# A change to a kernel

A Trainium2 kernel in Tile. Each change is traced through the code before it is run; then its result is given, and at the end why.

## The reference

~~~python
import numpy as np
import jax
import jax.numpy as jnp
def _softmax(x, axis=-1):
    return jax.nn.softmax(x, axis=axis)
def _gelu(x):
    return jax.nn.gelu(x, approximate=True)
def _silu(x):
    return jax.nn.silu(x)
def _sigmoid(x):
    return jax.nn.sigmoid(x)
def _layernorm(x, axis=-1, eps=1e-05):
    m = jnp.mean(x, axis=axis, keepdims=True)
    v = jnp.var(x, axis=axis, keepdims=True)
    return (x - m) / jnp.sqrt(v + eps)
def _scatter_add(tgt, idx, src, axis=0):
    return tgt.at[idx].add(src)
def _segment_sum(src, seg, n):
    return jax.ops.segment_sum(src, seg, n)
kernel_name = 'mk_prb_d1_jaxref_r2_e63069'
def setup_inputs(seed: int=0):
    np.random.seed(seed)
    _w = jnp.asarray
    def _L0_attn_setup():
        import jax, jax.numpy as jnp
        import numpy as np
        B, N, DM, H = (1, 1024, 512, 16)
        CURV = 1.0
        key = jax.random.key(seed)
        ks = jax.random.split(key, 5)
        s = 1.0 / np.sqrt(DM)
        x = jax.random.normal(ks[0], (B, N, DM), dtype=jnp.float32)
        Wq = jax.random.uniform(ks[1], (DM, DM), jnp.float32, -s, s)
        Wk = jax.random.uniform(ks[2], (DM, DM), jnp.float32, -s, s)
        Wv = jax.random.uniform(ks[3], (DM, DM), jnp.float32, -s, s)
        Wo = jax.random.uniform(ks[4], (DM, DM), jnp.float32, -s, s)
        return {'x': x, 'Wq': Wq, 'Wk': Wk, 'Wv': Wv, 'Wo': Wo}
    _L0_attn_in = _L0_attn_setup()
    def _L0_ffn_setup():
        import jax, jax.numpy as jnp
        import numpy as np
        INT4_QMAX = 7.0
        def simulate_quantize_int4(w):
            scale = jnp.max(jnp.abs(w)) / INT4_QMAX
            q = jnp.clip(jnp.round(w / scale), -8.0, 7.0)
            return q * scale
        key = jax.random.key(seed)
        k_x, k_w, k_bias, k_a, k_b = jax.random.split(key, 5)
        d_in, features, rank = (512, 512, 16)
        x = jax.random.normal(k_x, (4, 4096, d_in), dtype=jnp.float32)
        kernel = jax.random.normal(k_w, (d_in, features), dtype=jnp.float32)
        bias = jax.random.normal(k_bias, (features,), dtype=jnp.float32)
        a = jax.random.normal(k_a, (d_in, rank), dtype=jnp.float32) * (1.0 / np.sqrt(d_in))
        b = jax.random.normal(k_b, (rank, features), dtype=jnp.float32) * 0.01
        return {'x': x, 'kernel': kernel, 'bias': bias, 'a': a, 'b': b}
    _L0_ffn_in = _L0_ffn_setup()
    _d = {'L0_attn_x': _L0_attn_in['x'], 'L0_attn_Wq': _L0_attn_in['Wq'], 'L0_attn_Wk': _L0_attn_in['Wk'], 'L0_attn_Wv': _L0_attn_in['Wv'], 'L0_attn_Wo': _L0_attn_in['Wo'], 'L0_ffn_kernel': _L0_ffn_in['kernel'], 'L0_ffn_bias': _L0_ffn_in['bias'], 'L0_ffn_a': _L0_ffn_in['a'], 'L0_ffn_b': _L0_ffn_in['b']}
    _x0 = _d['L0_attn_x']
    _d['L0_attn_x'] = jax.random.normal(jax.random.fold_in(jax.random.key(seed), 1), (8, 1024, 512), dtype=_x0.dtype)
    del _x0
    return _d
def reference(L0_attn_x, L0_attn_Wq, L0_attn_Wk, L0_attn_Wv, L0_attn_Wo, L0_ffn_kernel, L0_ffn_bias, L0_ffn_a, L0_ffn_b):
    def _L0_attn_ref(x, Wq, Wk, Wv, Wo):
        import jax, jax.numpy as jnp
        import numpy as np
        B, N, DM, H = (1, 1024, 512, 16)
        CURV = 1.0
        b, n, d = x.shape
        hd = d // H
        def split_heads(t):
            return t.reshape(b, n, H, hd).transpose(0, 2, 1, 3)
        q = split_heads(x @ Wq.T)
        k = split_heads(x @ Wk.T)
        v = split_heads(x @ Wv.T)
        q_norm_sq = jnp.sum(q * q, axis=-1, keepdims=True)
        k_norm_sq = jnp.sum(k * k, axis=-1)[:, :, None, :]
        qk = jnp.einsum('bhnd,bhmd->bhnm', q, k)
        diff_sq = jnp.maximum(q_norm_sq + k_norm_sq - 2.0 * qk, 0.0)
        denom = jnp.maximum((1.0 - CURV * q_norm_sq) * (1.0 - CURV * k_norm_sq), 1e-06)
        cosh_arg = jnp.maximum(1.0 + 2.0 * CURV * diff_sq / denom, 1.0)
        distance = jnp.where(cosh_arg > 1.0, jnp.arccosh(jnp.maximum(cosh_arg, 1.0 + 1e-12)), 0.0)
        attn = jax.nn.softmax(-distance, axis=-1)
        out = jnp.einsum('bhnm,bhmd->bhnd', attn, v)
        out = out.transpose(0, 2, 1, 3).reshape(b, n, d)
        return out @ Wo.T
    def _L0_ffn_ref(x, kernel, bias, a, b):
        import jax, jax.numpy as jnp
        import numpy as np
        INT4_QMAX = 7.0
        def simulate_quantize_int4(w):
            scale = jnp.max(jnp.abs(w)) / INT4_QMAX
            q = jnp.clip(jnp.round(w / scale), -8.0, 7.0)
            return q * scale
        w = simulate_quantize_int4(kernel)
        y = jnp.einsum('bsd,df->bsf', x, w) + bias
        lora = jnp.einsum('bsr,rf->bsf', jnp.einsum('bsd,dr->bsr', x, a), b)
        return y + lora
    x = L0_attn_x
    xn = _layernorm(x, axis=-1)
    x = x + _L0_attn_ref(xn, L0_attn_Wq, L0_attn_Wk, L0_attn_Wv, L0_attn_Wo) + _L0_ffn_ref(xn, L0_ffn_kernel, L0_ffn_bias, L0_ffn_a, L0_ffn_b)
    return x
_drawn_inputs = setup_inputs
def setup_inputs(seed=0):
    import zlib
    import numpy as np
    out = dict(_drawn_inputs(seed))
    spreads = {}
    factors = {'L0_attn_Wq': 8.0,
     'L0_attn_Wk': 8.0,
     'L0_attn_Wv': 8.0,
     'L0_attn_Wo': 8.0,
     'L0_ffn_a': 8.0,
     'L0_ffn_b': 8.0}
    for name, (base, spread) in spreads.items():
        noise = np.random.default_rng([zlib.crc32(name.encode()), seed]).standard_normal(out[name].shape)
        drawn = base * np.exp(spread * noise) if base else spread * noise
        out[name] = jnp.asarray(drawn.astype(out[name].dtype))
    for name, factor in factors.items():
        out[name] = (out[name] * factor).astype(out[name].dtype)
    return out
~~~

## The kernel

This version passes the check below. Parts that the changes do not touch are left out, as marked.

~~~python
import concourse.bass as bass
import concourse.tile as tile
from collections import deque
from concourse import mybir
from concourse._compat import with_exitstack
from concourse.masks import make_identity
F32 = mybir.dt.float32
F32R = mybir.dt.float32r
AF = mybir.ActivationFunctionType
ALU = mybir.AluOpType
AX = mybir.AxisListType
P = 128
HD = 32
N = 1024
HALF = 512
KT = 8
D = 512
DC = 4
LN_EPS = 1e-5
ROUND = 12582912.0
# ... lines 21 to 26 stand in the diff
class Fast:
    def __init__(self, ctx, tc, x, WqT, WkT, WvT, WoT, Wf, bias, laT, lb, out, least):
        self.tc, self.nc = tc, tc.nc
        self.x, self.out, self.least = x, out, least
        self.W = dict(q=WqT, k=WkT, v=WvT, o=WoT, f=Wf)
        self.bias, self.laT, self.lb = bias, laT, lb
        self.B = x.shape[0] // N
        self.const = ctx.enter_context(tc.tile_pool(name="const", bufs=1))
        self.pool = ctx.enter_context(tc.tile_pool(name="work", bufs=1))
        self.dram = ctx.enter_context(tc.tile_pool(name="dram", bufs=2, space=bass.MemoryType.DRAM))
# ... lines 37 to 45 stand in the diff
    def m(self, shape):
        self.uid += 1
        tag = "m"
        if self.prologue:
            self.flip = (self.flip + 1) % 4
            if self.flip:
                return self.ps.tile([P, 2 * HALF], F32, tag="psc", name=f"mp_{self.uid}", bufs=3)[
# ... lines 53 to 61 stand in the diff
        make_identity(nc, self.ident)
# ... lines 63 to 69 stand in the diff
            c = self.const.tile([P, 1], F32, tag=name, name=name)
            nc.gpsimd.memset(c, value)
            return c
        self.b_zero = constant(0.0, "b_zero")
        self.b_one = constant(1.0, "b_one")
        self.b_m1 = constant(-1.0, "b_m1")
        self.b_eps = constant(LN_EPS, "b_eps")
        self.fg = self.const.tile([64, 4], F32, tag="fg", name="fg")
        for rows, values in ((slice(0, 32), (0.0, 2.0, 2.0, 0.0)), (slice(32, 64), (1.0, 0.0, 0.0, 1.0))):
            for i, v in enumerate(values):
                nc.gpsimd.memset(self.fg[rows, i : i + 1], v)
        self.norm_min = self.const.tile([64, P], F32, tag="norm_min", name="norm_min")
        nc.gpsimd.memset(self.norm_min, 3e38)
    def split_weight(self, which, scratch, layout):
        nc = self.nc
        w = self.t([P, DC, D], "opq", 2)
        hi = self.t([P, DC, D], "opk", 2)
        src = self.W[which].rearrange("(c p) o -> p c o", p=P)
        for c in range(DC):
            nc.scalar.dma_start(w[:, c, :], src[:, c, :])
        if which == "f":
            self.quantise(w)
        nc.scalar.activation(r_(hi), w, AF.Copy)
        nc.vector.tensor_tensor(r_(w), w, hi, ALU.subtract)
        for i, part in enumerate((hi, w)):
            layout(scratch, i, part)
    def quantise(self, wf):
# ... lines 97 to 103 left out
        row = self.m([1, P])
# ... lines 105 to 109 left out
        scale = self.t([P, 1], "q_scale")
# ... lines 111 to 120 left out
        for c in range(DC):
            ab = self.m([P, D])
            nc.tensor.matmul(ab, la[:, c * P : (c + 1) * P], lb, start=True, stop=True)
            nc.vector.scalar_tensor_tensor(wf[:, c, :], wf[:, c, :], scale, ab, ALU.mult, ALU.add)
    def weights_qk(self):
        nc, dram = self.nc, self.dram
        self.wqk_d = dram.tile([DC, P, 2, 2, DC, P], F32, tag="wqk_d", name="wqk_d", bufs=1)
        for i, which in enumerate("qk"):
            def layout(d, j, part, i=i):
                for g in range(DC):
                    nc.sync.dma_start(d[g, :, i, j, :, :], part[:, :, g * P : (g + 1) * P])
            self.split_weight(which, self.wqk_d, layout)
    def weights_v(self):
        nc, dram = self.nc, self.dram
        self.wv_d = dram.tile([2, P, 2, DC, 2 * P], F32, tag="wv_d", name="wv_d", bufs=1)
        def layout(d, j, part):
            for h in range(2):
                nc.sync.dma_start(d[h, :, j, :, :], part[:, :, h * 2 * P : (h + 1) * 2 * P])
        self.split_weight("v", self.wv_d, layout)
    def weights_big(self):
        nc, dram = self.nc, self.dram
        self.big_d = {}
        for which in "fo":
            self.big_d[which] = dram.tile([P, 2, DC, D], F32, tag=f"w{which}_d", name=f"w{which}_d", bufs=1)
            def layout(d, j, part):
# ... lines 146 to 164 stand in the diff
    def passes(self, po, lhs, rhs, last=True):
        nc = self.nc
        n = 0
        for c in range(DC):
            for i, j in ((0, 0), (0, 1), (1, 0)):
                nc.tensor.matmul(po, r_(lhs(i, c)), r_(rhs(j, c)), start=(n == 0), stop=(last and n == 11))
# ... lines 171 to 181 stand in the diff
        xts = [self.xin[b, t] for t in (2 * k, 2 * k + 1)]
        for j, xt in enumerate(xts):
            stats = self.t([P, nc.vector.BN_STATS_DIM], "stats", 2)
            nc.vector.bn_stats(stats, xt)
# ... lines 186 to 194 stand in the diff
        nc.vector.tensor_scalar(nt, nt, -0.5, 1.5, ALU.mult, ALU.add)
        nc.vector.tensor_tensor(rs, rs, nt, ALU.mult)
# ... lines 197 to 204 stand in the diff
            self.xnT = self.t([P, 2, DC, N], "xnT")
        xnT = self.xnT
        xt = self.xin.pop((b, t))
        ptr = self.m([P, DC * P])
        for c in range(DC):
            nc.tensor.transpose(ptr[:, c * P : (c + 1) * P], xt[:, c * P : (c + 1) * P], self.ident)
            yield 0.11
# ... lines 212 to 218 stand in the diff
        nc.scalar.copy(r_(hi), src)
# ... lines 220 to 330 stand in the diff
        nc = self.nc
# ... lines 332 to 347 stand in the diff
        for k in range(2):
            part = vs[:, k * P : (k + 1) * P]
# ... lines 350 to 359 stand in the diff
                nc.tensor.matmul(
                    pv[hf * 64 : (hf + 1) * 64, i : i + 1],
                    vs[:, i * 64 : (i + 1) * 64],
                    self.ones[:, 0:1],
                    start=True,
                    stop=True,
                )
                yield 0.16
        yield None
# ... lines 369 to 389 stand in the diff
        yield T_MM
        n = 0
        for c in range(DC):
            for i, j in ((0, 0), (0, 1), (1, 0)):
                nc.tensor.matmul(po, r_(xnT[:, i, c, toks]), r_(big[:, j, c, :]), start=False, stop=(n == 11))
                n += 1
                yield T_MM
# ... lines 397 to 421 stand in the diff
            yield T_MM
# ... lines 423 to 431 stand in the diff
        opq, opk = self.ops[pair]
        psc = self.ps.tile([P, N], F32, tag="psc", name=f"psc_{i}", bufs=3)
        for hf in range(2):
            cols = slice(hf * HALF, (hf + 1) * HALF)
            nc.tensor.matmul(
# ... lines 437 to 466 stand in the diff
        if kt == 0:
            self.pav[pair] = self.ps.tile([P, HALF], F32, tag="pav", name=f"pav_{pair}", bufs=1)
        pav = self.pav[pair]
        v = self.v[b, g // 2][g % 2]
        for hf in range(2):
            for hh in range(2):
                q = hf * 2 + hh
                c0 = pr * 64 + hh * HD
                nc.tensor.matmul(
                    pav[q * HD : (q + 1) * HD, :],
                    v[:, kt, c0 : c0 + HD],
                    self.w[pair * 16 + kt * 2 + hh][:, hf * HALF : (hf + 1) * HALF],
                    start=(kt == 0),
                    stop=(kt == KT - 1),
                )
    def den_item(self, pair, part):
        nc = self.nc
        pd = self.m([P, HALF])
        for k in range(2):
            for hf in range(2):
                for hh in range(2):
                    q = hf * 2 + hh
                    ws = self.ws[pair, part * 2 + k, hh]
                    nc.tensor.matmul(
                        pd[q * HD : (q + 1) * HD, :],
                        self.ones[:, 0:HD],
                        ws[:, hf * HALF : (hf + 1) * HALF],
                        start=(k == 0),
                        stop=(k == 1),
                    )
                    yield 0.235
        yield None
        ds = self.t([P, HALF], "ds", 2)
        nc.scalar.copy(ds, pd)
# ... lines 501 to 558 stand in the diff
            items.append((b0, due, cost, f, args))
        for b in range(B):
            s = b * S
# ... lines 562 to 596 stand in the diff
        def drain(gen):
            for c in gen:
                if c is None:
                    self.now += 1
# ... lines 601 to 654 stand in the diff
                if due <= i + 160:
# ... lines 656 to 666 stand in the diff
                    if it[3] == self.den_item:
                        urgent = None
                c = next(cur, "end")
# ... lines 670 to 682 stand in the diff
        nc.sync.dma_start(row, mn)
        one = self.t([1, 1], "mn1")
        nc.vector.tensor_reduce(one, row, AX.X, ALU.min)
        nc.vector.tensor_scalar(one, one, NORM_LEAST, None, ALU.is_ge)
        nc.sync.dma_start(self.least, one)
@with_exitstack
def fast_block(ctx, tc, *args):
    Fast(ctx, tc, *args).run()
def kernel(**inputs):
    import numpy as np
    import concourse.bacc as bacc
    from concourse.bass_utils import run_bass_kernel_spmd
    x = np.asarray(inputs["L0_attn_x"])
    B, N_, D_ = x.shape
    def transposed(name):
        return np.ascontiguousarray(np.asarray(inputs[name]).T)
    arrays = {
        "x": np.ascontiguousarray(x.reshape(B * N_, D_)),
# ... lines 701 to 705 left out
        "bias": np.ascontiguousarray(inputs["L0_ffn_bias"]).reshape(1, D_),
# ... lines 707 to 710 left out
    args = [
        nc.dram_tensor(f"in_{n}", a.shape, mybir.dt.from_np(a.dtype), kind="ExternalInput").ap()
        for n, a in arrays.items()
    ]
    args.append(nc.dram_tensor("out_0", (B * N_, D_), F32, kind="ExternalOutput").ap())
    args.append(nc.dram_tensor("least", (1, 1), F32).ap())
# ... lines 717 to 729 left out
~~~

## The check

Each version is built for the chip and then run in the instruction-level simulator with its race detector on. The run must end, and the outputs must be finite and agree with the reference within bounds. A version can fail by a data race, a semaphore race, a deadlock, NaN or inf, wrong values, a read of memory that it has not written, or a refusal by the build. The simulator fills memory that was never written with NaN and refuses most reads of bytes that still belong to an earlier tile. Tile gives a tile its slot at its first write; tiles of one tag take their slots in the order in which the code first writes them, while other ready work may be reordered; a deadlock over slots is found when the kernel is built.

## Change 1, to the kernel above

~~~diff
--- before.py
+++ after.py
@@ -21,6 +21,9 @@
 SQRT_SET = 3
 KR = 102
 NORM_LEAST = 16.0
+CAP = 2.4
+LAG = 6
+W = 11
 T_MM = 0.216
 def r_(ap):
     return ap.bitcast(F32R)
@@ -37,9 +40,10 @@
         self.ps = ctx.enter_context(tc.tile_pool(name="ps", bufs=1, space=bass.MemoryType.PSUM))
         self.uid = 0
         self.events = {}
-        self.now = -1000
+        self.now = -200
         self.prologue = True
         self.flip = 0
+        self.stalls = 0
     def t(self, shape, tag, bufs=1, pool=None):
         self.uid += 1
         return (pool or self.pool).tile(shape, F32, tag=tag, name=f"{tag}_{self.uid}", bufs=bufs)
@@ -53,9 +57,12 @@
                     : shape[0], : shape[1]
                 ]
         return self.ps.tile(shape, F32, tag=tag, name=f"m_{self.uid}", bufs=1)
+    def after(self, steps, f, *args):
+        self.events.setdefault(max(self.now + steps, self.now + 1), []).append((f, args))
     def at(self, step, f, *args):
-        assert step > self.now, (step, self.now)
-        self.events.setdefault(step, []).append((f, args))
+        self.after(step - self.now, f, *args)
+    def dma(self, steps, dst, src):
+        self.after(steps, lambda: self.nc.sync.dma_start(dst, src))
     def setup(self):
         nc = self.nc
         self.ident = self.const.tile([P, P], F32, tag="ident", name="ident")
@@ -63,7 +70,7 @@
         self.head_sum = self.const.tile([P, HD], F32, tag="head_sum", name="head_sum")
         nc.gpsimd.memset(self.head_sum, 0.0)
         for h in range(4):
-            nc.gpsimd.memset(self.head_sum[h * HD : (h + 1) * HD, h : h + 1], 1.0)
+            nc.gpsimd.memset(self.head_sum[h * HD : (h + 1) * HD, 8 * h : 8 * h + 1], 1.0)
         self.ones = self.const.tile([P, P], F32, tag="ones", name="ones")
         nc.gpsimd.memset(self.ones, 1.0)
         def constant(value, name):
@@ -146,19 +153,21 @@
                 nc.sync.dma_start(d[:, j, :, :], part)
             self.split_weight(which, self.big_d[which], layout)
         self.bias2 = self.const.tile([2, D], F32, tag="bias2", name="bias2")
-        b0 = self.t([1, D], "row", 6)
-        b1 = self.t([1, D], "row", 6)
+        b0 = self.t([1, D], "row", 3)
+        b1 = self.t([1, D], "row", 3)
         nc.scalar.dma_start(b0, self.bias)
         nc.vector.tensor_copy(r_(b1), b0)
         nc.vector.tensor_tensor(r_(b0), b0, b1, ALU.subtract)
         nc.sync.dma_start(self.bias2[0:1, :], b1)
         nc.sync.dma_start(self.bias2[1:2, :], b0)
-    def load_wqk(self, g):
-        self.wqk = self.t([P, 2, 2, DC, P], "wqk")
-        self.nc.sync.dma_start(self.wqk, self.wqk_d[g])
-    def load_wv(self, h):
-        self.wv = self.t([P, 2, DC, 2 * P], "wv")
-        self.nc.sync.dma_start(self.wv, self.wv_d[h])
+    def load_w(self, kind, n):
+        w = self.t([P, 2 * 2 * DC * P], "wst")
+        if kind == "qk":
+            self.wqk = w.rearrange("p (w i c o) -> p w i c o", w=2, i=2, c=DC)
+            self.nc.sync.dma_start(self.wqk, self.wqk_d[n])
+        else:
+            self.wv = w.rearrange("p (i c o) -> p i c o", i=2, c=DC)
+            self.nc.sync.dma_start(self.wv, self.wv_d[n])
     def load_big(self, which):
         self.big = self.t([P, 2, DC, D], "big")
         self.nc.sync.dma_start(self.big, self.big_d[which])
@@ -171,11 +180,14 @@
                 n += 1
                 yield
     def ln_load(self, b, k):
-        for t in (2 * k, 2 * k + 1):
-            xt = self.t([P, D], "row", 6)
-            r0 = b * N + t * P
-            self.nc.sync.dma_start(xt, self.x[r0 : r0 + P, :])
-            self.xin[b, t] = xt
+        xt = self.t([P, 2, D], "row", 3)
+        self.nc.sync.dma_start(xt, self.tokens(self.x, b, 2 * k))
+        for j in range(2):
+            self.xin[b, 2 * k + j] = xt[:, j, :]
+    @staticmethod
+    def tokens(ap, b, t):
+        r0 = b * N + t * P
+        return ap[r0 : r0 + 2 * P, :].rearrange("(t p) d -> p t d", p=P)
     def ln_stats(self, b, k):
         nc = self.nc
         mv = self.t([P, 2, 2], "mv", 2)
@@ -186,9 +198,14 @@
             nc.vector.bn_aggr(mv[:, j, :], stats)
         rs = self.t([P, 2], "rs", 2)
         ve = self.t([P, 2], "ve", 2)
+        nc.vector.tensor_scalar(ve, mv[:, :, 1], LN_EPS, None, ALU.add)
+        self.after(1, self.ln_root, b, k, mv, rs, ve, xts)
+    def ln_root(self, b, k, mv, rs, ve, xts):
+        self.nc.scalar.activation(rs, ve, AF.Sqrt)
+        self.after(1, self.ln_apply, b, k, mv, rs, ve, xts)
+    def ln_apply(self, b, k, mv, rs, ve, xts):
+        nc = self.nc
         nt = self.t([P, 2], "nt_", 2)
-        nc.vector.tensor_scalar(ve, mv[:, :, 1], LN_EPS, None, ALU.add)
-        nc.scalar.activation(rs, ve, AF.Sqrt, bias=self.b_zero)
         nc.vector.reciprocal(rs, rs)
         nc.vector.tensor_tensor(nt, rs, rs, ALU.mult)
         nc.vector.tensor_tensor(nt, nt, ve, ALU.mult)
@@ -197,8 +214,16 @@
         for j, xt in enumerate(xts):
             nc.vector.tensor_scalar(xt, xt, mv[:, j, 0:1], rs[:, j : j + 1], ALU.subtract, ALU.mult)
         self.normed |= {(b, 2 * k), (b, 2 * k + 1)}
+    def ln_start(self, b):
+        for k in range(2):
+            self.ln_load(b, k)
+            self.after(3 + k, self.ln_stats, b, k)
+        yield 0.0
     def ln_item(self, b, t):
         nc = self.nc
+        if t == 0 and b:
+            self.ln_load(b, 2)
+            self.after(2, self.ln_stats, b, 2)
         while (b, t) not in self.normed:
             yield None
         if t == 0:
@@ -212,7 +237,7 @@
         yield None
         if t == 1:
             self.ln_load(b, 3)
-            self.at(self.now + 2, self.ln_stats, b, 3)
+            self.after(2, self.ln_stats, b, 3)
         src = ptr.rearrange("p (c j) -> p c j", c=DC)
         hi = xnT[:, 0, :, t * P : (t + 1) * P]
         lo = xnT[:, 1, :, t * P : (t + 1) * P]
@@ -220,111 +245,114 @@
         nc.vector.tensor_tensor(r_(lo), src, hi, ALU.subtract)
     def project_item(self, b, g, w, hf):
         nc = self.nc
+        while self.chains < b * DC + g:
+            yield None
         if w == 0 and hf == 0:
             self.raw = [self.t([P, N], f"raw{i}") for i in range(2)]
-            self.n2 = self.t([64, N], "hi")
-            self.sq = {}
+            self.sq = [self.t([P, N], "w", W) for _ in range(2)]
         raw, wqk, xnT = self.raw, self.wqk, self.xnT
         pp = self.m([P, HALF])
         cols = slice(hf * HALF, (hf + 1) * HALF)
         for _ in self.passes(pp, lambda i, c: wqk[:, w, i, c, :], lambda i, c: xnT[:, i, c, cols]):
             yield T_MM
         if w == 1 and hf == 1:
-            bg = b * DC + g + 1
-            if bg < self.B * DC:
-                self.load_wqk(bg % DC)
+            if g in (0, 2):
+                self.load_w("v", g // 2)
+            elif g == 1 or b + 1 < self.B:
+                self.load_w("qk", (g + 1) % DC)
         yield None
-        sq = self.t([P, HALF], "sq", 2)
-        self.sq[w] = sq
-        nc.scalar.activation(sq, pp, AF.Square, bias=self.b_zero)
+        nc.scalar.activation(self.sq[w][:, cols], pp, AF.Square)
         nc.vector.tensor_scalar(raw[w][:, cols], pp, 1.0 if w else -2.0, None, ALU.mult)
-    def square_sums_item(self, b, g, hf):
-        nc = self.nc
-        sq, n2 = self.sq, self.n2
-        pn = self.m([64, HALF])
+    def square_sums_item(self, b, g):
+        nc = self.nc
+        pn = self.m([P, HALF])
+        for hf in range(2):
+            for w in range(2):
+                q = w * 2 + hf
+                nc.tensor.matmul(
+                    pn[q * HD : (q + 1) * HD, :],
+                    self.head_sum,
+                    self.sq[w][:, hf * HALF : (hf + 1) * HALF],
+                    start=True,
+                    stop=True,
+                )
+                yield 0.235
+        yield None
+        n2 = self.t([P, HALF], "w", W)
+        nc.scalar.copy(n2, pn)
+        self.after(1, self.norm_rows, dict(raw=self.raw, n2=n2, bg=(b, g)))
+    def norm_rows(self, st):
+        nq = self.dram.tile([2, 4, 2, HALF], F32, tag="nq", name=f"nq_{self.now}", bufs=2)
         for w in range(2):
-            nc.tensor.matmul(pn[w * HD : (w + 1) * HD, :], self.head_sum, sq[w], start=True, stop=True)
-            yield 0.46
-        yield None
-        nc.vector.tensor_copy(n2[:, hf * HALF : (hf + 1) * HALF], pn)
-        if hf == 1:
-            raw = self.raw
-            n = self.now
-            self.nt = self.t([64, P], "nt")
-            for w in range(2):
-                nc.sync.dma_start(
-                    self.nt[w * 32 : (w + 1) * 32, :], n2[w * HD : w * HD + 4, :].rearrange("h (s j) -> h s j", j=P)
-                )
-            st = dict(raw=raw, nt=self.nt, bg=(b, g))
-            self.at(n + 2, self.norms, st)
+            src = st["n2"][w * 64 : (w + 1) * 64 : 8, :]
+            self.nc.sync.dma_start(nq[w].rearrange("h f j -> f h j"), src)
+        st["box"] = self.t([64, 7, P], "w", W)
+        nt = st["nt"] = st["box"][:, 0, :]
+        self.nc.sync.dma_start(nt, nq.rearrange("w h f (s j) -> (w h f s) j", j=P))
+        self.after(3, self.norms, st)
     def norms(self, st):
         nc = self.nc
         nt = st["nt"]
         nc.vector.tensor_tensor(self.norm_min, self.norm_min, nt, ALU.min)
         fg = self.fg
-        xy = self.t([64, 2, P], "nxy")
-        hi = self.t([64, 2, P], "nhi")
-        lo, r = xy, hi[:, 0, :]
+        xy = st["box"][:, 1:3, :]
+        lh = st["box"][:, 3:7, :].rearrange("p (l e) j -> p l e j", l=2)
+        hi = lh[:, 1, :, :]
+        r = hi[:, 0, :]
         nc.vector.tensor_scalar(r, nt, 1.0, None, ALU.subtract)
         nc.vector.reciprocal(r, r)
         nc.vector.tensor_scalar(xy[:, 0, :], nt, fg[:, 1:2], fg[:, 0:1], ALU.mult, ALU.add)
         nc.vector.tensor_scalar(xy[:, 1, :], nt, fg[:, 3:4], fg[:, 2:3], ALU.mult, ALU.add)
         for i in range(2):
             nc.vector.tensor_tensor(xy[:, i, :], xy[:, i, :], r, ALU.mult)
-        nb = self.dram.tile([2, 4, N], F32, tag="nb", name=f"nb_{self.now}", bufs=2)
-        nd = self.dram.tile([2, 6, 4, N], F32, tag="nd", name=f"nd_{self.now}", bufs=2)
+        nc.vector.tensor_copy(r_(hi), xy)
+        nc.vector.tensor_tensor(r_(lh[:, 0, :, :]), xy, hi, ALU.subtract)
+        st["xy"], st["lh"] = xy, lh
+        self.after(1, self.spread, st)
+    def spread(self, st):
+        nc = self.nc
+        nb = self.dram.tile([2, 2, 4, N], F32, tag="nb", name=f"nb_{self.now}", bufs=2)
+        nc.sync.dma_start(nb.rearrange("e w h (s j) -> (w h s) e j", j=P), st["xy"])
+        st["bc"] = [self.t([P, N], "w", W) for _ in range(2)]
         for w in range(2):
-            rows = slice(w * 32, (w + 1) * 32)
-            nc.sync.dma_start(nb[w].rearrange("h (s j) -> (h s) j", j=P), xy[rows, 1 - w, :])
-        nc.vector.tensor_copy(r_(hi), xy)
-        nc.vector.tensor_tensor(r_(lo), xy, hi, ALU.subtract)
-        for w, parts in ((0, (hi, lo, hi)), (1, (hi, hi, lo))):
-            rows = slice(w * 32, (w + 1) * 32)
-            for i, part in enumerate(parts):
-                dst = nd[w, 2 * i : 2 * i + 2].rearrange("e h (s j) -> (h s) e j", j=P)
-                nc.sync.dma_start(dst, part[rows, :, :])
-        st["nd"] = nd
-        st["nb"] = nb
-        st["od"] = self.dram.tile([2, 2, P, N], F32, tag="od", name=f"od_{self.now}", bufs=2)
-        n = self.now
-        self.spread(st, 0)
-        self.at(n + 3, self.scale, st, 0)
-    def spread(self, st, w):
-        bc = self.t([P, N], "hi")
-        for h in range(4):
-            self.nc.sync.dma_start(bc[h * HD : (h + 1) * HD, :], st["nb"][w, h].partition_broadcast(HD))
-        st["bc"] = bc
+            nc.sync.dma_start(st["bc"][w], nb[1 - w, w].unsqueeze(1).to_broadcast([4, HD, N]))
+        nd = st["nd"] = self.dram.tile([8, 2, 4, N], F32, tag="nd", name=f"nd_{self.now}", bufs=2)
+        dst = nd.rearrange("e w h (s j) -> (w h s) e j", j=P)
+        lh = st["lh"]
+        nc.sync.dma_start(dst[:, 0:4, :], lh.rearrange("p l e j -> p (l e) j"))
+        for i in (1, 0):
+            nc.sync.dma_start(dst[:, 6 - 2 * i : 8 - 2 * i, :], lh[:, i, :, :])
+        st["od"] = self.dram.tile([2, 3, P, N], F32, tag="od", name=f"od_{self.now}", bufs=2)
+        self.after(3, self.scale, st, 0)
+        self.after(4, self.scale, st, 1)
     def scale(self, st, w):
-        nc = self.nc
         raw = st["raw"][w]
-        nc.gpsimd.tensor_tensor(raw, raw, st["bc"], ALU.mult)
-        hi = self.t([P, N], "hi")
-        nc.scalar.copy(r_(hi), raw)
-        nc.sync.dma_start(st["od"][w, 0], hi)
-        n = self.now
-        self.at(n + 1, self.scale_lo, st, w, hi)
-    def scale_lo(self, st, w, hi):
-        nc = self.nc
-        raw = st["raw"][w]
-        nc.gpsimd.tensor_tensor(r_(raw), raw, hi, ALU.subtract)
-        nc.sync.dma_start(st["od"][w, 1], raw)
-        if w == 0:
-            self.spread(st, 1)
-            self.at(self.now + 2, self.scale, st, 1)
-            return
-        b, g = st["bg"]
-        pr = (b * DC + g) * 2
-        self.at(max(self.now + 1, pr * 16 - 15), self.operands, st, 0, pr)
-        self.at(max(self.now + 2, pr * 16 + 1), self.operands, st, 1, pr + 1)
+        self.nc.vector.tensor_tensor(raw, raw, st["bc"][w], ALU.mult)
+        self.after(1, self.scale_hi, st, w)
+    def scale_hi(self, st, w):
+        hi = st["bc"][w]
+        self.nc.scalar.copy(r_(hi), st["raw"][w])
+        dst = st["od"][w, 1 - w : 3 - w].rearrange("i p n -> p i n")
+        self.dma(1, dst, hi.unsqueeze(1).to_broadcast([P, 2, N]))
+        self.after(1, self.scale_lo, st, w)
+    def scale_lo(self, st, w):
+        raw, hi = st["raw"][w], st["bc"][w]
+        self.nc.vector.tensor_tensor(r_(raw), raw, hi, ALU.subtract)
+        self.dma(1, st["od"][w, 2 * w], raw)
+        if w == 1:
+            self.chains += 1
+            b, g = st["bg"]
+            pr = (b * DC + g) * 2
+            self.waiting += [(st, 0, pr), (st, 1, pr + 1)]
     def operands(self, st, i, pair):
         nc = self.nc
         ops = []
         for w, tag in ((0, "opq"), (1, "opk")):
             op = self.t([KR, 2, N], tag, 2)
-            for j, part in enumerate((0, 0, 1) if w == 0 else (0, 1, 0)):
-                src = st["od"][w, part, i * 64 : (i + 1) * 64, :].rearrange("(h d) n -> d h n", h=2)
-                nc.sync.dma_start(op[j * HD : (j + 1) * HD, :, :], src)
-            nc.sync.dma_start(op[96:KR, :, :], st["nd"][w, :, 2 * i : 2 * i + 2, :])
+            for hh in range(2):
+                h = 2 * i + hh
+                nc.sync.dma_start(op[0:96, hh, :], st["od"][w, :, h * HD : (h + 1) * HD, :])
+            nc.sync.dma_start(op[96:KR, :, :], st["nd"][2 * w : 2 * w + 6, w, 2 * i : 2 * i + 2, :])
             ops.append(op)
         self.ops[pair] = ops
     def value_item(self, b, h, t):
@@ -332,16 +360,21 @@
         if t == 0:
             self.v[b, h] = [self.t([P, KT, P], "v", 3) for _ in range(2)]
         v, xnT, wv = self.v[b, h], self.xnT, self.wv
-        pv = self.m([P, 2 * P])
-        toks = slice(t * P, (t + 1) * P)
-        for _ in self.passes(pv, lambda i, c: xnT[:, i, c, toks], lambda i, c: wv[:, i, c, :]):
-            yield T_MM / 2
-        if t == KT - 1:
-            self.load_wv(1 - h)
+        pv = self.m([P, 2 * 2 * P])
+        for j in range(2):
+            toks = slice((t + j) * P, (t + j + 1) * P)
+            po = pv[:, j * 2 * P : (j + 1) * 2 * P]
+            for _ in self.passes(po, lambda i, c: xnT[:, i, c, toks], lambda i, c: wv[:, i, c, :]):
+                yield T_MM / 2
+        if t == KT - 2:
+            self.load_w("qk", 1 + 2 * h)
         yield None
+        src = pv.rearrange("p (j k d) -> p j k d", j=2, k=2)
         for k in range(2):
-            nc.vector.tensor_copy(v[k][:, t, :], pv[:, k * P : (k + 1) * P])
-    def value_sum_item(self, b, h):
+            nc.scalar.copy(v[k][:, t : t + 2, :], src[:, :, k, :])
+        if t == KT - 2:
+            self.after(1, self.value_sum, b, h)
+    def value_sum(self, b, h):
         nc = self.nc
         v = self.v[b, h]
         vs = self.t([P, 2 * P], "ds", 2)
@@ -350,10 +383,10 @@
             nc.gpsimd.tensor_tensor(part, v[k][:, 0, :], v[k][:, 1, :], ALU.add)
             for t in range(2, KT):
                 nc.gpsimd.tensor_tensor(part, part, v[k][:, t, :], ALU.add)
-        yield 0.0
-        yield None
-        yield None
-        yield None
+        self.vs[b, h] = vs
+    def value_sum_item(self, b, h):
+        nc = self.nc
+        vs = self.vs.pop((b, h))
         pv = self.m([P, 4])
         for i in range(4):
             for hf in range(2):
@@ -369,21 +402,15 @@
         sv = self.t([P, 4], "sv", 2)
         nc.vector.tensor_copy(sv, pv)
         self.sv[b, h] = sv
-    def ffn_load(self, b, t):
-        xr = self.t([P, D], "row", 6)
-        r0 = b * N + t * P
-        self.nc.sync.dma_start(xr, self.x[r0 : r0 + P, :])
-        return xr
     def ffn_item(self, b, t):
         nc = self.nc
         if t == 0:
-            self.park[b] = self.dram.tile([KT, P, D], F32, tag="park", name=f"park_{b}", bufs=2)
+            self.park[b] = self.dram.tile([KT // 2, P, 2, D], F32, tag="park", name=f"park_{b}", bufs=2)
         xnT, big = self.xnT, self.big
-        xr = self.ffn_load(b, t)
-        if t == KT - 2 and b + 1 < self.B:
-            for k in range(2):
-                self.at(self.now + 1, self.ln_load, b + 1, k)
-                self.at(self.now + 4 + k, self.ln_stats, b + 1, k)
+        if t % 2 == 0:
+            self.xr = self.t([P, 2, D], "row", 3)
+            nc.sync.dma_start(self.xr, self.tokens(self.x, b, t))
+        xr = self.xr[:, t % 2, :]
         po = self.m([P, D])
         toks = slice(t * P, (t + 1) * P)
         nc.tensor.matmul(po, r_(self.ones2), r_(self.bias2), start=True, stop=False)
@@ -397,25 +424,26 @@
         if t == KT - 1:
             self.load_big("o")
         yield None
-        if t == KT - 1 and b + 1 < self.B:
-            self.at(self.now + 1, self.ln_load, b + 1, 2)
-            self.at(self.now + 3, self.ln_stats, b + 1, 2)
         nc.vector.tensor_tensor(xr, po, xr, ALU.add)
-        nc.sync.dma_start(self.park[b][t], xr)
+        if t % 2:
+            self.dma(1, self.park[b][t // 2], self.xr)
     def out_load(self, b, t):
         nc = self.nc
+        if t % 2 == 0:
+            self.pk[b, t] = self.t([P, 2, D], "row", 3)
+            nc.sync.dma_start(self.pk[b, t], self.park[b][t // 2])
         aT = self.t([P, 2, DC, P], "aT", 2)
-        nc.sync.dma_start(aT, self.attn[b][t])
-        pk = self.t([P, D], "row", 6)
-        nc.sync.dma_start(pk, self.park[b][t])
-        self.out_in[b, t] = (aT, pk)
+        src = self.attn[b].rearrange("i (c p) n -> p i c n", p=P)
+        nc.sync.dma_start(aT, src[:, :, :, t * P : (t + 1) * P])
+        self.out_in[b, t] = aT
     def out_item(self, b, t):
         nc = self.nc
         if (b, t) not in self.out_in:
             self.out_load(b, t)
-        if t + 1 < KT:
+        if t + 1 < KT and t != 5:
             self.out_load(b, t + 1)
-        aT, pk = self.out_in.pop((b, t))
+        aT, pk = self.out_in.pop((b, t)), self.pk[b, t // 2 * 2]
+        row = pk[:, t % 2, :]
         big = self.big
         po = self.m([P, D])
         for _ in self.passes(po, lambda i, c: aT[:, i, c, :], lambda i, c: big[:, i, c, :]):
@@ -423,9 +451,9 @@
         if t == KT - 1 and b + 1 < self.B:
             self.load_big("f")
         yield None
-        nc.vector.tensor_tensor(pk, po, pk, ALU.add)
-        r0 = b * N + t * P
-        nc.sync.dma_start(self.out[r0 : r0 + P, :], pk)
+        nc.vector.tensor_tensor(row, po, row, ALU.add)
+        if t % 2:
+            self.dma(1, self.tokens(self.out, b, t - 1), self.pk.pop((b, t - 1)))
     def scores(self, i):
         nc = self.nc
         pair, kt, hh = i // 16, (i % 16) // 2, i % 2
@@ -437,30 +465,33 @@
                 psc[:, cols], r_(opk[:, hh, kt * P : (kt + 1) * P]), r_(opq[:, hh, cols]), start=True, stop=True
             )
         self.psc[i] = psc
+    @staticmethod
+    def on_pool(i):
+        return i % 8 in (1, 3, 5)
     def act1(self, i):
-        nc = self.nc
-        w = self.t([P, N], "w", 7)
-        self.w[i] = w
-        nc.scalar.activation(w, self.psc[i], AF.Relu, bias=self.b_zero)
+        self.w[i] = self.t([P, N], "w", W)
+        self.nc.scalar.activation(self.w[i], self.psc[i], AF.Relu)
     def mid(self, i):
         w = self.w[i]
-        if i % 8 not in (3, 6):
-            self.nc.vector.scalar_tensor_tensor(w, self.psc[i], 2.0, w, ALU.add, ALU.mult)
+        psc = self.psc[i]
+        self.s[i] = w
+        if self.on_pool(i):
+            self.s[i] = self.t([P, N], "w", W)
+            self.psc.pop(i)
+        self.nc.vector.scalar_tensor_tensor(self.s[i], psc, 2.0, w, ALU.add, ALU.mult)
     def act2(self, i):
-        w = self.w[i]
-        if i % 8 in (3, 6):
-            self.nc.scalar.activation(w, w, AF.Square, bias=self.b_one)
-            self.nc.scalar.activation(w, w, AF.Sqrt, bias=self.b_m1)
+        self.nc.scalar.activation(self.s[i], self.s[i], AF.Sqrt)
+    def weight(self, i):
+        w, s = self.w[i], self.s.pop(i)
+        if self.on_pool(i):
+            self.nc.gpsimd.tensor_tensor(w, w, s, ALU.subtract)
         else:
-            self.nc.scalar.activation(w, w, AF.Sqrt, bias=self.b_zero)
-    def weight(self, i):
-        self.nc.vector.scalar_tensor_tensor(self.w[i], self.psc.pop(i), 0.0, self.w[i], ALU.max, ALU.subtract)
+            self.nc.vector.scalar_tensor_tensor(w, self.psc.pop(i), 0.0, s, ALU.max, ALU.subtract)
     def presum(self, i):
         pair, kt, hh = i // 16, (i % 16) // 2, i % 2
-        if kt % 2 == 1:
-            ws = self.t([P, N], "ws", 5)
-            self.nc.gpsimd.tensor_tensor(ws, self.w[i - 2], self.w[i], ALU.add)
-            self.ws[pair, kt // 2, hh] = ws
+        ws = self.t([P, N], "ws", 5)
+        self.nc.gpsimd.tensor_tensor(ws, self.w[i - 2], self.w[i], ALU.add)
+        self.ws[pair, kt // 2, hh] = ws
     def average(self, pair, kt):
         nc = self.nc
         b, g, pr = pair // 8, (pair % 8) // 2, pair % 2
@@ -501,58 +532,61 @@
         if part == 0:
             self.dc[pair] = self.t([P, 2, 16], "dc", 2)
         dc = self.dc[pair]
-        for q in range(4):
-            nc.sync.dma_start(
-                dc[q * HD : (q + 1) * HD, part, :], ds[q * HD : q * HD + 1, :].rearrange("o (p j) -> o p j", j=16)
-            )
+        self.dma(1, dc[:, part, :], ds[0:P:HD, :])
         if part == 1:
-            self.at(self.now + 2, self.inverse, pair)
+            self.after(3, self.inverse, pair)
     def inverse(self, pair):
         nc = self.nc
         dc = self.dc.pop(pair)
         rec = self.t([P, 16], "rec", 2)
         nc.vector.scalar_tensor_tensor(rec, dc[:, 0, :], float(N), dc[:, 1, :], ALU.add, ALU.add)
         nc.vector.reciprocal(rec, rec)
+        self.after(1, self.inverse_rows, pair, rec)
+    def inverse_rows(self, pair, rec):
+        nc = self.nc
         rd = self.dram.tile([4, HALF], F32, tag="rd", name=f"rd_{pair}", bufs=2)
         nc.sync.dma_start(rd.rearrange("q (p j) -> (q p) j", j=16), rec)
         rb = self.t([P, HALF], "ds", 2)
-        for q in range(4):
-            nc.sync.dma_start(rb[q * HD : (q + 1) * HD, :], rd[q].partition_broadcast(HD))
-        self.at(self.now + 3, self.normalise, pair, rb)
+        nc.sync.dma_start(rb, rd.unsqueeze(1).to_broadcast([4, HD, HALF]))
+        self.after(3, self.normalise, pair, rb)
     def evacuate(self, pair):
-        nc = self.nc
         b, g, pr = pair // 8, (pair % 8) // 2, pair % 2
         o = self.t([P, HALF], "o", 1)
         sv = self.sv[b, g // 2]
         i = (g % 2) * 2 + pr
-        nc.vector.tensor_scalar(o, self.pav.pop(pair), sv[:, i : i + 1], None, ALU.add)
+        self.nc.scalar.activation(o, self.pav.pop(pair), AF.Identity, bias=sv[:, i : i + 1])
         self.o[pair] = o
     def normalise(self, pair, rb):
-        nc = self.nc
+        o = self.o.pop(pair)
+        self.nc.vector.tensor_tensor(o, o, rb, ALU.mult)
+        self.after(1, self.normalise_hi, pair, o)
+    def normalise_hi(self, pair, o):
+        hi = self.t([P, HALF], "oh", 1)
+        self.nc.scalar.copy(r_(hi), o)
+        self.after(1, self.normalise_lo, pair, o, hi)
+    def normalise_lo(self, pair, o, hi):
         b, g, pr = pair // 8, (pair % 8) // 2, pair % 2
         if pair % 8 == 0:
-            self.attn[b] = self.dram.tile([KT, P, 2, DC, P], F32, tag="attn", name=f"attn_{b}", bufs=2)
-        o = self.o.pop(pair)
-        hi = self.t([P, HALF], "oh", 1)
-        nc.gpsimd.tensor_tensor(o, o, rb, ALU.mult)
-        nc.scalar.copy(r_(hi), o)
-        nc.gpsimd.tensor_tensor(r_(o), o, hi, ALU.subtract)
-        for hf in range(2):
-            for j, part in enumerate((hi, o)):
-                dst = self.attn[b][hf * 4 : (hf + 1) * 4, pr * 64 : (pr + 1) * 64, j, g, :].rearrange("t p j -> p t j")
-                nc.sync.dma_start(dst, part[hf * 64 : (hf + 1) * 64, :].rearrange("p (t j) -> p t j", j=P))
+            self.attn[b] = self.dram.tile([2, D, N], F32, tag="attn", name=f"attn_{b}", bufs=2)
+        self.nc.vector.tensor_tensor(r_(o), o, hi, ALU.subtract)
+        r0 = g * P + pr * 64
+        for j, part in enumerate((hi, o)):
+            self.dma(1, self.attn[b][j, r0 : r0 + 64, :].rearrange("p (f j) -> f p j", f=2), part)
     def run(self):
         nc = self.nc
-        self.ops, self.v, self.sv, self.park, self.attn, self.out_in = {}, {}, {}, {}, {}, {}
+        self.ops, self.v, self.vs, self.sv, self.park, self.attn, self.out_in = {}, {}, {}, {}, {}, {}, {}
+        self.s = {}
         self.psc, self.w, self.ws, self.pav, self.dc, self.o = {}, {}, {}, {}, {}, {}
         B = self.B
         S = 128
-        self.xin, self.normed = {}, set()
+        self.xin, self.normed, self.chains = {}, set(), 0
+        self.waiting, self.pk = [], {}
         for k in range(3):
             self.ln_load(0, k)
         self.setup()
         self.ones2 = self.ones[0:2, :]
         self.weights_qk()
+        self.weights_v()
         T = B * S
         items = deque()
         def add(b0, due, cost, f, *args):
@@ -562,35 +596,49 @@
             for t in range(KT):
                 add(-10000, s - 28, 0.44, self.ln_item, b, t)
             def project(g):
-                nb, due = s + g * 32 - 30, s + g * 32 - 16
+                nb, due = -10000, s + g * 32 - 18
                 for hf in range(2):
                     for w in range(2):
                         add(nb, due, 12 * T_MM, self.project_item, b, g, w, hf)
-                    add(nb, due, 0.92, self.square_sums_item, b, g, hf)
+                add(nb, due, 0.94, self.square_sums_item, b, g)
             def value(h):
-                for t in range(KT):
-                    add(-10000, s + 64 * h - 3, 6 * T_MM, self.value_item, b, h, t)
+                for t in range(0, KT, 2):
+                    add(-10000, s + 64 * h - 3, 12 * T_MM, self.value_item, b, h, t)
+            def value_sum(h):
                 add(-10000, s + 64 * h + 4, 1.28, self.value_sum_item, b, h)
+            def project_out(t0, t1):
+                for t in range(t0, t1):
+                    add(s + 16, s + S - 42, 12 * T_MM, self.out_item, b - 1, t)
             def ffn(t0, t1):
                 for t in range(t0, t1):
-                    add(-10000, s + S - 36, 13 * T_MM, self.ffn_item, b, t)
+                    add(-10000, s + S - 60, 13 * T_MM, self.ffn_item, b, t)
+            last = b + 1 == B
             project(0)
+            if b > 1:
+                for t in (6, 7):
+                    add(-10000, s - 4, 12 * T_MM, self.out_item, b - 2, t)
             value(0)
             project(1)
+            value_sum(0)
+            ffn(0, 4)
+            project(2)
+            ffn(4, 7)
+            value(1)
+            ffn(7, 8)
+            value_sum(1)
+            if b == 0:
+                add(-10000, s + S - 42, 0.0, self.ln_start, b + 1)
             if b:
-                for t in range(KT):
-                    add(s + 20, s + 44, 12 * T_MM, self.out_item, b - 1, t)
-            project(2)
-            value(1)
-            ffn(0, 2)
+                project_out(0, 2)
             project(3)
-            ffn(2, 8)
+            if b:
+                project_out(2, 8 if last else 5)
+            if b and not last:
+                add(-10000, s + S - 42, 0.0, self.ln_start, b + 1)
+                project_out(5, 6)
         for k in range(3):
             self.ln_stats(0, k)
-        self.load_wqk(0)
-        n_first = 8 + 6
-        self.now = -200
-        done_weights = False
+        self.load_w("qk", 0)
         def run_events():
             for f, args in self.events.pop(self.now, ()):
                 f(*args)
@@ -601,54 +649,71 @@
                     run_events()
         for k in range(8):
             drain(items.popleft()[3](0, k))
-        for k in range(6):
+        for k in range(5):
             it = items.popleft()
             drain(it[3](*it[4]))
-        self.weights_v()
-        self.load_wv(0)
-        for k in range(9):
+        for k in range(4):
             it = items.popleft()
             drain(it[3](*it[4]))
-        while any(k <= -15 for k in self.events):
+        while len(self.waiting) < 2:
             self.now += 1
             run_events()
+        self.now += 1
+        run_events()
+        self.operands(*self.waiting.pop(0))
         assert 0 in self.ops, (self.now, self.events.keys())
-        ev = [(k, fa) for k, fa in self.events.items()]
         self.weights_big()
         self.load_big("f")
         self.now = -1
-        self.events = {max(k, 0): fa for k, fa in ev}
+        before, self.events = self.events, {}
+        for k in sorted(before):
+            self.events.setdefault(max(k, 0), []).extend(before[k])
         self.prologue = False
         self.scores(0)
         cur = None
         credit = 0.0
         urgent = None
+        paused = False
         i = 0
-        while i < T + 4 or items or self.events or cur is not None:
-            self.now = i
-            run_events()
-            if i < T:
+        self.now = -1
+        while i < T + LAG or items or self.events or cur is not None:
+            self.now += 1
+            go = i + 1 >= T or (i + 1) // 16 in self.ops
+            if go and i < T:
                 self.act1(i)
-            if i + 1 < T:
-                self.scores(i + 1)
-            if i < T:
+                if i + 1 < T:
+                    self.scores(i + 1)
                 self.mid(i)
-            if 0 <= i - 1 < T:
+            if paused:
+                c = next(cur, "end")
+                paused = c is None
+                if c == "end":
+                    cur = None
+                elif c is not None:
+                    credit -= c
+            if go and 0 <= i - 1 < T:
                 self.act2(i - 1)
                 self.weight(i - 1)
-            if i % 2 and 0 <= i - 5 < T:
-                j = (i - 5) // 4 * 4 + 2 + (i - 5) % 4 // 2
-                self.presum(j)
-                if j % 8 == 7:
-                    items.appendleft((i, i + 1, 1.88, self.den_item, (j // 16, j % 16 // 8)))
-                    urgent = i + 2
-            av = i % 2 == 0 and 0 <= i - 4 < T
+            j = {5: 2, 7: 3, 0: 6, 1: 7}.get(i % 8)
+            if go and j is not None:
+                j = i - {2: 3, 3: 4, 6: 2, 7: 2}[j]
+                if 0 <= j < T:
+                    self.presum(j)
+                    if j % 8 == 7:
+                        items.appendleft((i, i + 200, 0.0, self.den_item, (j // 16, j % 16 // 8)))
+                        urgent = i + 4
+            av = go and i % 2 == 0 and 0 <= i - LAG < T
             if av:
-                j = (i - 4) // 2
+                j = (i - LAG) // 2
                 pair, kt = j // KT, j % KT
                 self.average(pair, kt)
                 if kt == KT - 1:
-                    self.at(i + 1, self.evacuate, pair)
+                    self.after(1, self.evacuate, pair)
+            if self.waiting and self.waiting[0][2] * 16 - 15 <= i:
+                self.operands(*self.waiting.pop(0))
+            run_events()
+            if not go:
+                self.stalls += 1
             rate, cum = 0.0, 0.0
             for b0, due, cost, f, args in items:
                 cum += cost
@@ -656,11 +721,11 @@
                     rate = max(rate, cum / max(due - i, 1))
                 else:
                     break
-            credit += rate + (-0.47 if av else 0.47) if i < T else 1e9
-            credit = min(credit, 4.0) if i < T else 1e9
-            while credit > 0 or urgent is not None and i >= urgent:
+            credit = min(credit + rate + 0.235, 6.0) if i < T else 1e9
+            spent = 0.47 if av else 0.0
+            while not paused and (credit > 0 and (spent < CAP or i >= T) or urgent is not None and i >= urgent):
                 if cur is None:
-                    if not items or items[0][0] > i:
+                    if not items or items[0][0] > i - 0:
                         break
                     it = items.popleft()
                     cur = it[3](*it[4])
@@ -670,13 +735,16 @@
                 if c == "end":
                     cur = None
                 elif c is None:
+                    paused = True
                     break
                 else:
                     credit -= c
-            i += 1
-            if i == T:
+                    spent += c
+            i += go
+            if go and i == T:
                 for t in range(KT):
                     items.append((i + 16, i + 20, 12 * T_MM, self.out_item, (B - 1, t)))
+        import sys; print("stalls", self.stalls, file=sys.stderr)
         mn = self.t([64, 1], "mn")
         nc.vector.tensor_reduce(mn, self.norm_min, AX.X, ALU.min)
         row = self.t([1, 64], "mnr")
~~~

### Trace

1. Hunks in order:
   - Constants `CAP`, `LAG`, `W` and helpers `after` and `dma` (deferred emission).
   - `head_sum` ones move to columns 8h.
   - Tag "row" goes from 6 tiles of [P,D] to 3 of [P,2,D]. "wqk" and "wv" merge into "wst".
   - LayerNorm is split into stats, root and apply, and `ln_start` is added.
   - Squares, norm rows, box and broadcasts move to tag "w" (11 slots). DRAM tiles `nq`, `nb`, `nd`, `od` are new or reshaped.
   - `operands` makes fewer DMAs. `value_item` takes two token tiles.
   - `ffn_item` and `out_item` use paired rows. `attn` becomes [2,D,N].
   - Pool takes the subtraction for i%8 in 1, 3, 5. The denominator and normalise DMAs are fused.
   - The item order and main loop are rewritten.

2. Norm rows. With q = 2w+hf, head h sits at `pn` row 32q+8h. `n2[w*64:(w+1)*64:8]` gives 8 rows in order (f, h), and the target is `nq[w]` viewed as "f h j". Reading "(w h f s) j" gives 2·4·2·4 = 64 rows, row 32w+8h+4f+s, which is the old layout. The four matmuls write four separate quadrants, each with `start=True`. `n2` copies all 128 rows, and zero columns of `head_sum` make the others finite. This agrees.

3. Do the split operands still pair correctly? `od[0]` holds hi at 1:3 and lo at 0. `od[1]` holds hi at 0:2 and lo at 2. The products are lo·hi, hi·hi and hi·lo. `nd` receives lo,hi at 0:4, hi at 4:6 and lo at 6:8. The q slice 0:6 is lo,hi,hi and the k slice 2:8 is hi,hi,lo. Rows 96:102 match 6. `nb[1 - w, w]` picks 2r for q and r for k, as before. The algebra is intact.

4. Slots of "w".
   - At an even i after `act1`, w(i-6)..w(i) are live (7) plus s(i-1), so 8.
   - The chain adds at most two `sq` or two `bc` outside the event call. In `spread`, box and two `bc` join at most 7 others, so 10.
   - The late presum at i%8=7 reads w(i-6) with 7 live.
   - `while self.chains < b * DC + g` keeps a second chain out. Eleven slots hold.

5. Slots of "row", the tight place. After `out_item(b-1,5)` ends, `ln_item(b+1,0)` may at once emit `ln_load(b+1, 2)`, while the store of `pk(4)` is deferred one step by `self.dma(1, ...)`. Three tiles are live: two x pairs and that pk. The load must wait for a slot, which the store can free, and the store needs only its own addition. Ready work may pass the waiting load, so there is no cycle.

6. Weight slot "wst": project 0 uses qk0 and ends with v0. Value 0 ends with `load_w("qk", 1 + 2 * h)` = qk1. Project 1 ends with qk2, project 2 with v1, value 1 with qk3, and project 3 with qk0 for the next batch. Each consumer finds its own weights.

7. Space: "w" grows 7 to 11 slots (+16 KiB). "sq" (4), "hi" (4), one 8 KiB weight tag and nt/nxy/nhi (2.5) go away, so the sum falls about 2.5 KiB. PSUM stays at 3·2 + 1 + 1 = 8 banks.

8. DMA shapes. `dc[:, part, :]` is 128·16 elements and `ds[0:P:HD, :]` is 4·512, in the same order (q,p,j). The partition step is in dim 0, which is what the Trainium skill's DMA page demands. For aT the source dims i and c merge (4·128·1024 = D·N), leaving three. `attn` written as "f p j" against part rows 64f+p is correct.

9. Pool weight: `w - s` with w = relu(psc) and s = sqrt((psc+2)·relu) equals the VectorE formula. Both operands are in SBUF, so GpSimd touches no PSUM.

10. The single "big" tile now needs the same walk as "wst". Its callers are:
    - `self.load_big("f")` in the prologue;
    - `if t == KT - 1: self.load_big("o")` in `ffn_item`;
    - `if t == KT - 1 and b + 1 < self.B: self.load_big("f")` in `out_item`.

    Both item functions read `self.big` when they start, with no check of which matrix it holds. Formerly batch b ran all of `out_item(b-1, 0..7)` before `ffn(0, 2)`, so f and o alternated.

11. New order by hand.
    - b=0: `ffn(0,4)`, `ffn(4,7)`, `ffn(7,8)`. The last sets big = o.
    - b=1: ln, `project(0)`. The block `if b > 1` is skipped. Then value, project, then `ffn(0, 4)`. No `out_item` has run yet, since `project_out(0, 2)` comes after `ffn(7, 8)`.

    So `ffn_item(1, 0)` takes `big = self.big` holding Wo. All eight tiles of batch 1 compute xn·Wo plus bias instead of xn·Wf plus bias.

12. Does a later batch recover? At b=2, `out_item(0,6)` and `out_item(0,7)` run with o, then load f, and `ffn(2,·)` is right. Its end loads o and `out_item(1,0..5)` is right. This holds through b=6.

    At b=7, `out_item(5,7)` loads f, ffn loads o, and `project_out(2, 8)` runs batch 6 to t=7. There 6+1 < 8 loads f. The final appended `out_item(7,·)` then multiply the attention by Wf. Batch 7 is wrong too.

13. Size of the error: the quantised kernel has entries near unit scale, so xn·Wf has a spread around 20. Wo is uniform within ±0.35, giving a spread of a few. The difference fills whole batches and is finite, because both matrices are loaded and their tiles written. Tile orders the loads with their readers, so no race arises from it.

14. Remaining: `value_sum` sets `self.vs` one step after the last value item. `value_sum_item` comes after project(1) or ffn 7, each longer than a step, so the pop finds it. The prologue pops 8+5+4 items, matching the new counts.

15. Weighing: steps 2 to 9 and 14 show no build, slot or race fault. Steps 11 and 12 are certain on every schedule, since the order is fixed by the item list. The forecast is finite outputs that miss the reference in batches 1 and 7.

Verdict before the run: it gives wrong values (chance of passing: 5 in 100).

### Result

The version produced NaN or inf.

~~~text
NonfiniteError: od_14_915 has 32768 nan elements, 33.33333333333333%
~~~

## Trying a fix

One third of 98304 elements is NaN: 3·32·1024, the read `st["od"][w, :, h * HD : (h + 1) * HD, :]`, with one 32·1024 part unwritten. `od_14` marks spread at step 14. Then `scale(st, 1)` runs at 18, `scale_lo` at 20, and its `self.dma(1, ...)` stores lo at 21. But 20 already fills `waiting`; at 21 pair 2, due since 17, reaches `operands` before `run_events`. The read precedes the store in program order, so nothing orders it after. The `self.waiting +=` line must follow the store; moving `run_events` up would let step 20 read even earlier. Steps 11 and 12 name a second, finite fault: keep f after batch 0's ffn, reload it only for batch b+2.

~~~diff
--- before.py
+++ after.py
@@ -344,5 +344,5 @@
             b, g = st["bg"]
             pr = (b * DC + g) * 2
-            self.waiting += [(st, 0, pr), (st, 1, pr + 1)]
+            self.after(1, self.waiting.extend, [(st, 0, pr), (st, 1, pr + 1)])
     def operands(self, st, i, pair):
         nc = self.nc
@@ -422,5 +422,5 @@
                 n += 1
                 yield T_MM
-        if t == KT - 1:
+        if t == KT - 1 and b:
             self.load_big("o")
         yield None
@@ -449,5 +449,5 @@
         for _ in self.passes(po, lambda i, c: aT[:, i, c, :], lambda i, c: big[:, i, c, :]):
             yield T_MM
-        if t == KT - 1 and b + 1 < self.B:
+        if t == KT - 1 and b + 2 < self.B:
             self.load_big("f")
         yield None
~~~

The lo store and the registration share one event list, store first, so every `operands` call follows all three stores. With eight batches, f serves ffn 0 and 1, each later ffn follows an out item that reloads f, and Wo stays for the last two outputs. No tile or slot is added. The risk is a step's shift in operand loads, perhaps a stall, or another fault that the NaN hid; passing is likelier than not. Chance of passing: 77 in 100.

The patched version passed the check.

The run confirms that the NaN is gone and that outputs agree; it was not run on a chip. The patch cures both faults: the first hunk registers the pairs only after the lo store is emitted, and the other two drop the loads that replaced a matrix still needed. The two `load_big` hunks were not run alone. Where a pair is already due, the first hunk gives up one step in which its operand loads could have been issued. "All three stores" is false of `od`: each w has two, the hi store filling two parts.

## Why change 1 failed

Tile takes dependencies from the order in which the code emits accesses, so a read depends on no store emitted later. Before, `scale_lo` issued its store at once and set `operands` at `self.now + 1` or later.



A chip would be harmed too: operand rows would hold whatever that DRAM held before.

The trace in hindsight. Step 3's layouts hold, but it stopped there: it checked where `od[1]` keeps lo and not whether that store is emitted before its reader. Stepping `self.dma(1, ...)`, `self.waiting +=` and the place of `run_events()` by hand would have shown the inversion. In the prologue an extra `run_events()` before `operands` hides it; the main loop has no such call there.

Step 15's clearance therefore missed this read, and its forecast of "finite outputs" is false. Step 13's argument for finite values covers only the weight tiles.

Steps 10 to 12 found, from the item order, a real second fault that the failing run did not reach. The patched version does not have it: `and b` keeps f for batch 1, and `b + 2 < self.B` stops batch 6's last output item from loading f before batch 7's output.

To carry over. When a change defers the emission of a store but publishes its buffer immediately, step the event queue and the consumer's place in the loop by hand, and check that the store is emitted before the first read in the steady loop as well as the prologue.
